# A change to a kernel

A Trainium2 kernel in raw Bass. Each change is traced through the code before it is run; then its result is given, and at the end why.

## The inputs

From the reference program:

~~~python
kernel_name = 'mk_adj_resnorm_d2_adj_r2_8d173a'
~~~

The reference program's inputs, by name, type and shape:

~~~text
x: float32 [64, 128, 256]
adj: int32 [128, 128]
L0_gnn_W_heads: float32 [4, 256, 256]
L0_gnn_a_heads: float32 [4, 512]
L0_gnn_W_out: float32 [1024, 256]
L0_gnn_a_out: float32 [512]
L0_gnn_w1: float32 [256, 256]
L0_gnn_b1: float32 [256]
L0_gnn_w2: float32 [256, 256]
L0_gnn_b2: float32 [256]
L0_gnn_ln_gamma: float32 [256]
L0_gnn_ln_beta: float32 [256]
L1_gnn_Wq: float32 [256, 256]
L1_gnn_bq: float32 [256]
L1_gnn_Wk: float32 [256, 256]
L1_gnn_bk: float32 [256]
L1_gnn_Wv: float32 [256, 256]
L1_gnn_bv: float32 [256]
L1_gnn_Wo: float32 [256, 256]
L1_gnn_bo: float32 [256]
~~~

## The kernel

This version passes the check below. Parts that the changes do not touch are left out, as marked.

~~~python
from contextlib import ExitStack
import concourse.bass as bass
from concourse import mybir
F32 = mybir.dt.float32
F32R = mybir.dt.float32r
BF16 = mybir.dt.bfloat16
I32 = mybir.dt.int32
ALU = mybir.AluOpType
ACT = mybir.ActivationFunctionType
AX = mybir.AxisListType.X
P = 128
F = 256
KC = F // P
G = 2
HA = 4
O1 = HA * F
K1 = O1 // P
HM = 8
DH = F // HM
RT = P // DH
OB = HM // RT
MASKED = -1e11
SLOPE = 0.01
EPS = 1e-5
LAGS = {"X": 0, "A": 1, "B": 2, "D": 3, "C": 4, "E": 5}
LOW = 32
PRODUCTS = [
    ("add_scores_0", "b5", "A", "leaky_0"), ("add_scores_1", "b6", "A", "leaky_1"),
    ("proj", "b7", "E", "y2_ready"), ("qk_scores_0", "d0", "C", "qk_sub_0"), ("qk_scores_1", "d1", "C", "qk_sub_1"),
    ("ffn1", "b4", "D", "hid_high"), ("wh2_0", "b5", "B", "wh2_ready_0"), ("v", "b6", "C", "v_ready"),
    ("ffn2", "b4", "D", "y_ready"), ("wh2_1", "b7", "B", "wh2_ready_1"), ("wh_0", "d0", "A", "wh_ready_0"),
    ("wh_1", "d1", "A", "wh_ready_1"), ("p_t_0", "b5", "A", "p_t_ready_0"), ("p_t_1", "b6", "A", "p_t_ready_1"),
    ("qk_probs_t_0", "d0", "C", "qk_pt_ready_0"), ("f2_t", "b4", "B", "f2_t_ready"), ("gat_0", "d1", "A", "gat_ready_0"),
    ("x1_t", "b7", "D", "x1_t_low"), ("add2_scores", "b4", "B", "leaky2"), ("qk_probs_t_1", "d0", "C", "qk_pt_ready_1"),
    ("q", "b5", "D", "q_ready"), ("mha_t", "b6", "C", "mha_t_low"), ("f_t", "b4", "X", "f_t_low"),
    ("k", "b7", "D", "k_ready"), ("p2_t", "b5", "B", "p2_t_ready"), ("gat_1", "d0", "A", "gat_ready_1"),
    ("gat2", "b4", "B", "gat2_ready"),
]
PLACE = {product: place for product, place, _, _ in PRODUCTS}
class Count:
    def __init__(self, base, step=0, turn=None):
        self.base, self.step, self.turn = base, step, turn
    def first(self, n):
        return self.turn is None and self.base == n
    def plus(self, n):
        return Count(self.base + n, self.step, self.turn)
    def times(self, n):
        return Count(self.base * n, self.step * n, self.turn)
    def half(self):
        return Count(self.base // 2, self.step // 2, self.turn)
    def value(self):
        return self.base if self.turn is None else self.turn * self.step + self.base
def build(nc, x, xT, adj, W_heads, W_headsT, a_heads, W_out, W_outT, a_out, w1, b1, w2, b2, ln_gamma, ln_beta,
          WqT, bq, WkT, bk, WvT, bv, WoT, bo, eye, pick, pick2, out):
    NB = x.shape[0]
    NG = NB // G
    FULL = LAGS["E"] + 3
    TURNS = (NG - FULL) // 2
# ... lines 59 to 61 left out
    with ExitStack() as ctx:
        def sb(name, shape, dt=F32):
            return ctx.enter_context(nc.sbuf_tensor(name, shape, dt))
        def parts(name, shape):
            return [sb(name + "_high", shape, F32R), sb(name + "_low", shape, F32R)]
        wh_w = parts("wh_w", [P, KC, O1])
        wf_w = parts("wf_w", [P, KC, P])
# ... lines 69 to 72 left out
        wk_w = parts("wk_w", [P, KC, F])
# ... lines 74 to 83 left out
        colsum = sb("colsum", [P, F + 2])
        gamma_r = sb("gamma_r", [P, F])
        beta_r = sb("beta_r", [P, F])
        b2_r = sb("b2_r", [P, F])
# ... lines 88 to 90 left out
        bk_c = sb("bk_c", [P, OB])
# ... lines 92 to 95 left out
        x_t = parts("x_t", [P, KC, G, P])
        f_t = sb("f_t", [LOW + 2 * HA, G, P], F32R)
        add_p = sb("add_p", [P, HA, G, P])
        add_max = sb("add_max", [P, HA * G])
        add_sum = sb("add_sum", [P, HA * G])
        add_rec = sb("add_rec", [P, HA * G])
        add_pt = sb("add_pt", [P, HA, G, P])
        wh = sb("wh", [P, G, O1])
        gat_e = sb("gat_e", [P, G, O1])
        gat_g = sb("gat_g", [P, G, O1])
        gat_gp = parts("gat_gp", [P, G, K1, P])
        wh2 = sb("wh2", [P, G, F + 2])
# ... lines 108 to 122 left out
        stats = sb("stats", [P, G, 6])
        mv = sb("mv", [P, G, 2])
# ... lines 125 to 134 left out
        x1_t = parts("x1_t", [P, KC, G, P])
        q_s = sb("q_s", [P, OB, G, P])
        k_s = sb("k_s", [P, OB, G, P])
# ... lines 138 to 143 left out
        mha_t = parts("mha_t", [P, KC, G, P])
# ... lines 145 to 153 left out
        stage_wo = shared[:].rearrange("p (k n) -> p k n", k=K1)
# ... lines 155 to 157 left out
        stage_wot = qk_p[:].rearrange("p a b c d -> p (a b c d)").rearrange("p (oc k) -> p oc k", oc=KC)
# ... lines 159 to 166 left out
        def small_stage(i):
            s = stage_s if i < 4 else stage_s2
            i %= 4
            return s[:, i * KC * F:(i + 1) * KC * F].rearrange("p (k n) -> p k n", k=KC)
        bank = {"d0": ctx.enter_context(nc.psum_tensor("d0", [P, 1024], F32)),
                "d1": ctx.enter_context(nc.psum_tensor("d1", [P, 1024], F32))}
        for name in ("b4", "b5", "b6", "b7"):
            bank[name] = ctx.enter_context(nc.psum_tensor(name, [P, 512], F32))
        def at(product):
            return bank[PLACE[product]]
        by_name = {}
        def sems(names):
            new = {n: ctx.enter_context(nc.semaphore(n)) for n in names.split()}
            by_name.update(new)
            return new
        pe_done = sems("ffn1_done f_t_done qk_scores_done_0 qk_scores_done_1 ffn2_done add_scores_done_0 "
                    "add_scores_done_1 wh2_done_0 wh2_done_1 wh_done_0 wh_done_1 f2_t_done add2_scores_done "
                    "p2_t_done qk_probs_t_done_0 qk_probs_t_done_1 p_t_done_0 p_t_done_1 x1_t_done gat2_done "
                    "gat_done_0 gat_done_1 q_done k_done mha_t_done v_done proj_done")
        act_done = sems("x_t_high hid_ready hid_high f_t_high qk_exp_0 qk_exp_1 add_exp wh_ready_0 wh_ready_1 add2_exp "
                     "p2_t_ready qk_pt_ready_0 qk_pt_ready_1 p_t_ready_0 p_t_ready_1 x1_t_high gat2_exp gat2_high "
                     "slope_0 slope_1 slope2 gat_exp_0 gat_exp_1 q_ready k_ready mha_t_high v_ready gat_high_0 out_ready")
        dve_done = sems("x_t_low hid_low f_t_low qk_max_0 qk_max_1 qk_sub_0 qk_sub_1 y_ready y_stats y_mv "
                     "leaky_0 leaky_1 add_max_ready add_sub y_scaled y_added y1_stats y1_mv wh2_ready_0 wh2_ready_1 "
                     "f2_high f2_low add_sum_ready add_rec_ready add_norm x1_ready f2_t_ready leaky2 "
                     "add2_max_ready add2_sub add2_sum_ready add2_rec_ready add2_norm x1_t_low gat2_ready "
                     "gat2_low qk_sum_ready_0 qk_sum_ready_1 qk_rec_ready_0 qk_rec_ready_1 gat_ready_0 gat_ready_1 "
                     "gat_high_1 mha_t_low y2_ready y2_stats y2_mv")
# ... lines 195 to 197 left out
        x_landed = [ctx.enter_context(nc.semaphore(f"x_landed_{i}")) for i in range(2)]
        xres_landed = [ctx.enter_context(nc.semaphore(f"xres_landed_{i}")) for i in range(2)]
        stored = [ctx.enter_context(nc.semaphore(f"stored_{i}")) for i in range(2)]
# ... lines 201 to 203 left out
        def flat(t, names):
            return t.rearrange(f"p {names} -> p ({names})")
        block = ctx.enter_context(nc.Block())
        def iterations(eng, body):
            def one(it):
                g = {s: it.plus(-lag) for s, lag in LAGS.items()}
                live = {s for s, c in g.items() if it.turn is not None or 0 <= c.base < NG}
                body(g, live, it)
            for i in range(FULL):
                one(Count(i))
            with eng.Fori(0, TURNS) as turn:
                for u in range(2):
                    one(Count(FULL + u, 2, turn))
            for i in range(NG, NG + LAGS["E"]):
                one(Count(i))
# ... lines 219 to 256 left out
        def _(pe):
            def read(product, it):
                ring = [p for p in PRODUCTS if p[1] == PLACE[product]]
                here = [p[0] for p in ring].index(product)
                for back in range(1, 8 * len(ring)):
                    _, _, stage, last_read = ring[(here - back) % len(ring)]
                    before = it.plus((here - back) // len(ring) - LAGS[stage])
                    if it.turn is not None or 0 <= before.base < NG:
                        return by_name[last_read], before.plus(1).value()
                return prepared["wf_parts"], 1
# ... lines 267 to 274 left out
            def split_product(dst, lhs, rhs):
                n = len(lhs[0])
                for k in range(n):
                    for i, (a, b) in enumerate(((0, 0), (0, 1), (1, 0))):
                        mm = pe.matmul(dst, lhs[a][k], rhs[b][k], start=(k == 0 and i == 0),
                                       stop=(k == n - 1 and i == 2))
                return mm
            def chunks(pair, index):
                return [[index(t, k) for k in range(KC)] for t in pair]
            def body(g, live, it):
                X, A, B, D, C, E = [stage in live for stage in "XABDCE"]
# ... lines 286 to 320 left out
                def qk_scores(ob):
                    halves = [at("qk_scores_0"), at("qk_scores_1")]
                    tiles = [halves[r // 2][:, (r % 2) * 512:(r % 2 + 1) * 512] for r in range(RT)]
                    for b in range(G):
                        j = ob * G + b
                        for r in range(RT):
                            rows = slice(r * DH, (r + 1) * DH)
                            mm = pe.matmul(tiles[r][:, j * P:(j + 1) * P], q_s[rows, ob, b, :], k_s[rows, ob, b, :],
                                           start=False, stop=True, skip_group_check=True)
                            if j == OB * G - 1 and r == 1:
                                mm.then_inc(pe_done["qk_scores_done_0"], 1)
                    return mm
# ... lines 333 to 362 left out
                def wh2_product(b):
                    pe.wait_ge(*read(f"wh2_{b}", it))
                    ps = at(f"wh2_{b}")
                    pe.wait_ge(gat_high[b], n_b)
                    pe.wait_ge(pool_done[f"gat_low_{b}"], n_b)
                    mm = split_product(ps[:, 0:F + 2], [[t[:, b, k, :] for k in range(K1)] for t in gat_gp],
                                       [[t[:, k, :] for k in range(K1)] for t in wo_w])
                    mm.then_inc(pe_done[f"wh2_done_{b}"], 1)
# ... lines 371 to 394 left out
                def wh_product(b):
                    pe.wait_ge(*read(f"wh_{b}", it))
                    ps = at(f"wh_{b}")
                    for half in range(2):
                        cols = slice(half * 512, (half + 1) * 512)
                        mm = split_product(ps[:, cols], chunks(x_t, lambda t, k: t[:, k, b, :]),
                                           chunks(wh_w, lambda t, k: t[:, k, cols]))
                    mm.then_inc(pe_done[f"wh_done_{b}"], 1)
# ... lines 403 to 408 left out
                if A:
                    pe.wait_ge(dve_done["add_norm"], n_a)
                    for hp in range(HA // 2):
                        pe.wait_ge(*read(f"p_t_{hp}", it))
                        ps = at(f"p_t_{hp}")
                        for h in range(2):
# ... lines 415 to 420 left out
                def qk_probs_transposed(half):
                    pe.wait_ge(*read(f"qk_probs_t_{half}", it))
                    ps = at(f"qk_probs_t_{half}")
                    pe.wait_ge(pool_done[f"qk_norm_{half}"], n_c)
                    for r in range(2):
                        for j in range(OB * G):
                            c = (r * OB * G + j) * P
                            mm = pe.transpose(ps[:, c:c + P], qk_p[:, 2 * half + r, j // G, j % G, :], ident[:])
                    mm.then_inc(pe_done[f"qk_probs_t_done_{half}"], 1)
                if C:
                    qk_probs_transposed(0)
                if B:
                    pe.wait_ge(*read("f2_t", it))
                    ps = at("f2_t")
                    pe.wait_ge(dve_done["f2_low"], n_b)
                    for b in range(G):
                        mm = pe.transpose(ps[0:4, b * P:(b + 1) * P], f2[:, b, :], ident[:])
                    mm.then_inc(pe_done["f2_t_done"], 1)
                def gat_product(b):
                    pe.wait_ge(act_done["wh_ready_1"], n_a)
                    pe.wait_ge(act_done["p_t_ready_1"], n_a)
                    pe.wait_ge(*read(f"gat_{b}", it))
                    ps = at(f"gat_{b}")
                    for k in range(K1):
                        mm = pe.matmul(ps[:, k * P:(k + 1) * P], wh[:, b, k * P:(k + 1) * P],
                                       add_pt[:, k // KC, b, :], start=True, stop=True)
                    mm.then_inc(pe_done[f"gat_done_{b}"], 1)
                if A:
                    gat_product(0)
                if it.first(1):
                    pe.wait_ge(prepared["out_landed"], 16 * 3)
                    pe.wait_ge(dve_done["leaky_0"], 1)
                    for k in range(K1):
                        for oc in range(KC):
                            mm = pe.matmul(bank["b5"][:, 2 * k:2 * k + 2], stage_wot[:, oc, k * P:(k + 1) * P],
                                           ao_cols[:, oc], start=(oc == 0), stop=(oc == KC - 1))
                    mm.then_inc(prepared["out_scores"], 1)
                if D:
                    pe.wait_ge(*read("x1_t", it))
                    ps = at("x1_t")
                    pe.wait_ge(dve_done["x1_ready"], n_d)
# ... lines 462 to 466 left out
                if B:
                    pe.wait_ge(*read("add2_scores", it))
                    ps = at("add2_scores")
                    pe.wait_ge(dve_done["f2_t_ready"], n_b)
# ... lines 471 to 473 left out
                        pe.matmul(ps[:, b * P:(b + 1) * P], f2_t[:, b, :], pick2_r[:, 0, :], start=False, stop=False,
                                  skip_group_check=True)
                    pe.matmul(ps[:, 0:G * P], pick2_r[:, 1, :], f2_t[:].rearrange("p b n -> p (b n)"),
                              start=False, stop=True, skip_group_check=True).then_inc(pe_done["add2_scores_done"], 1)
                if C:
                    qk_probs_transposed(1)
                def qk_product(name, w):
                    pe.wait_ge(act_done["x1_t_high"], n_d)
                    pe.wait_ge(dve_done["x1_t_low"], n_d)
                    pe.wait_ge(*read(name, it))
                    ps = at(name)
                    for ob in range(OB):
                        mm = split_product(ps[:, ob * F:(ob + 1) * F],
                                           chunks(w, lambda t, k: t[:, k, ob * P:(ob + 1) * P]),
                                           chunks(x1_t, lambda t, k: t[:, k].rearrange("p b n -> p (b n)")))
                    mm.then_inc(pe_done[f"{name}_done"], 1)
                if D:
                    qk_product("q", wq_w)
                if C:
                    pe.wait_ge(*read("mha_t", it))
                    ps = at("mha_t")
                    pe.wait_ge(act_done["qk_pt_ready_1"], n_c)
                    pe.wait_ge(act_done["v_ready"], n_c)
                    for ob in range(OB):
                        for b in range(G):
                            c = (ob * G + b) * P
                            for r in range(RT):
                                mm = pe.matmul(ps[r * DH:(r + 1) * DH, c:c + P], v_s[:, b, ob * RT + r, :],
                                               qk_pt[:, r, ob, b, :], start=True, stop=True)
                    mm.then_inc(pe_done["mha_t_done"], 1)
                if X:
                    pe.wait_ge(*read("f_t", it))
                    ps = at("f_t")
                    pe.wait_ge(act_done["x_t_high"], n_x)
                    pe.wait_ge(dve_done["x_t_low"], n_x)
                    mm = split_product(ps[:, 0:G * P], chunks(wf_w, lambda t, k: t[:, k, :]),
                                       chunks(x_t, lambda t, k: t[:, k].rearrange("p b n -> p (b n)")))
                    mm.then_inc(pe_done["f_t_done"], 1)
                if D:
                    qk_product("k", wk_w)
                if B:
                    pe.wait_ge(*read("p2_t", it))
                    ps = at("p2_t")
                    pe.wait_ge(dve_done["add2_norm"], n_b)
                    for b in range(G):
                        mm = pe.transpose(ps[:, b * P:(b + 1) * P], add2_p[:, b, :], ident[:])
                    mm.then_inc(pe_done["p2_t_done"], 1)
                if A:
                    gat_product(1)
                if B:
                    pe.wait_ge(*read("gat2", it))
                    ps = at("gat2")
                    pe.wait_ge(act_done["p2_t_ready"], n_b)
                    for oc in range(KC):
                        for b in range(G):
# ... lines 529 to 534 left out
        def _(act):
# ... lines 536 to 541 left out
            def body(g, live, it):
                X, A, B, D, C, E = [stage in live for stage in "XABDCE"]
# ... lines 544 to 546 left out
                if A:
                    for hp in range(HA // 2):
                        act.wait_ge(pe_done[f"add_scores_done_{hp}"], n_a)
                        act.activation(flat(add_p[:, 2 * hp:2 * hp + 2], "h b m"), at(f"add_scores_{hp}")[:], ACT.Copy,
                                       scale=SLOPE).then_inc(act_done[f"slope_{hp}"], 1)
# ... lines 552 to 565 left out
                def qk_exp(half):
                    act.wait_ge(dve_done[f"qk_sub_{half}"], n_c)
                    t = qk_p[:, 2 * half:2 * half + 2].rearrange("p r o b m -> p (r o b m)")
                    act.activation(t, t, ACT.Exp, scale=float(DH) ** -0.5).then_inc(act_done[f"qk_exp_{half}"], 1)
# ... lines 570 to 576 left out
                def wh_copy(b):
                    act.wait_ge(pe_done[f"wh_done_{b}"], n_a)
                    a = act.activation(wh[:, b, :], at(f"wh_{b}")[:], ACT.Copy, bias=1.0)
                    a.then_inc(act_done[f"wh_ready_{b}"], 1)
# ... lines 581 to 596 left out
                def qk_probs_copy(half):
                    act.wait_ge(pe_done[f"qk_probs_t_done_{half}"], n_c)
                    act.activation(qk_pt[:, 2 * half:2 * half + 2].rearrange("p r o b m -> p (r o b m)"),
                                   at(f"qk_probs_t_{half}")[:], ACT.Copy).then_inc(act_done[f"qk_pt_ready_{half}"], 1)
# ... lines 601 to 607 left out
                if it.first(0):
# ... lines 609 to 611 left out
                    act.activation(pick_r[:], pick_f, ACT.Copy).then_inc(prepared["idents_ready"], 1)
                    act.activation(pick2_r[:], pick2_f[:], ACT.Copy).then_inc(prepared["idents_ready"], 1)
                    act.wait_ge(prepared["pool_constants"], 5)
                    act.activation(ones_r[:], ones, ACT.Copy).then_inc(prepared["idents_ready"], 1)
                    act.wait_ge(prepared["heads_landed"], 16 * KC)
                    act.activation(flat(wh_w[0][:], "k n"), stage_w, ACT.Copy).then_inc(prepared["wh_high"], 1)
                if D:
                    act.wait_ge(pe_done["x1_t_done"], n_d)
# ... lines 620 to 625 left out
                if A:
                    act.wait_ge(pe_done["gat_done_0"], n_a)
                    act.activation(gat_e[:, 0, :], at("gat_0")[:], ACT.Exp, bias=-1.0).then_inc(act_done["gat_exp_0"], 1)
                if it.first(1):
                    act.wait_ge(prepared["out_scores_copied"], 1)
                    act.activation(wo_w[0][:], stage_wo, ACT.Copy).then_inc(prepared["wo_high"], 1)
                if C:
                    qk_probs_copy(1)
                if B:
                    act.wait_ge(dve_done["add2_sub"], n_b)
                    t = add2_p[:].rearrange("p b m -> p (b m)")
                    act.activation(t, t, ACT.Exp).then_inc(act_done["add2_exp"], 1)
                if A:
                    act.wait_ge(dve_done["gat_ready_0"], n_a)
                    act.activation(flat(gat_gp[0][:, 0], "k n"), gat_g[:, 0], ACT.Copy).then_inc(act_done["gat_high_0"], 1)
                def add_bias(name, dst, bias):
                    act.wait_ge(pe_done[f"{name}_done"], n_d)
                    for ob in range(OB):
                        a = act.activation(dst[:, ob].rearrange("p b n -> p (b n)"), at(name)[:, ob * F:(ob + 1) * F],
                                           ACT.Identity, bias=bias[:, ob:ob + 1])
                    a.then_inc(act_done[f"{name}_ready"], 1)
                if D:
                    add_bias("q", q_s, bq_c)
                if C:
                    act.wait_ge(pe_done["mha_t_done"], n_c)
                    for ob in range(OB):
                        a = act.activation(mha_t[0][:, ob].rearrange("p b n -> p (b n)"), at("mha_t")[:, ob * F:(ob + 1) * F],
                                           ACT.Identity, bias=bv_c[:, ob:ob + 1])
                    a.then_inc(act_done["mha_t_high"], 1)
                if X:
                    act.wait_ge(pe_done["f_t_done"], n_x)
                    act.activation(f_t[:].rearrange("p b n -> p (b n)"), at("f_t")[0:LOW + 2 * HA, 0:G * P], ACT.Copy)\
                        .then_inc(act_done["f_t_high"], 1)
                if D:
                    add_bias("k", k_s, bk_c)
                if B:
                    act.wait_ge(pe_done["p2_t_done"], n_b)
                    act.activation(add2_pt[:].rearrange("p b n -> p (b n)"), at("p2_t")[:, 0:G * P], ACT.Copy)\
                        .then_inc(act_done["p2_t_ready"], 1)
                if A:
                    act.wait_ge(pe_done["gat_done_1"], n_a)
                    act.activation(gat_e[:, 1, :], at("gat_1")[:], ACT.Exp, bias=-1.0).then_inc(act_done["gat_exp_1"], 1)
                if B:
                    act.wait_ge(pe_done["gat2_done"], n_b)
                    act.activation(gat2_e.rearrange("p k b n -> p (k b n)"), at("gat2")[:], ACT.Exp,
                                   bias=-1.0).then_inc(act_done["gat2_exp"], 1)
                if E:
                    par = g["E"].base % 2
# ... lines 674 to 680 left out
                if B:
                    act.wait_ge(dve_done["gat2_ready"], n_b)
                    act.activation(gat2_gp[0][:], gat2_g, ACT.Copy).then_inc(act_done["gat2_high"], 1)
            iterations(act, body)
        @block.gpsimd
        def _(pool):
# ... lines 687 to 695 left out
            def inverse_deviation(var, vare, var_ready, vare_ready, rstd, rstd_ready, n):
                pool.wait_ge(var_ready, n)
                pool.tensor_tensor(vare[:], var, eps[:], ALU.add).then_inc(vare_ready, 1)
                pool.wait_ge(vare_ready, n)
                pool.tensor_tensor(rstd[:], vare[:], power[:], ALU.pow).then_inc(rstd_ready, 1)
            def body(g, live, it):
                A, D, C, E = ("A" in live), ("D" in live), ("C" in live), ("E" in live)
# ... lines 703 to 708 left out
                def qk_normalise(half):
                    pool.wait_ge(act_done[f"qk_exp_{half}"], n_c)
                    pool.wait_ge(dve_done[f"qk_rec_ready_{half}"], n_c)
                    t = qk_p[:, 2 * half:2 * half + 2].rearrange("p r o b m -> p (r o b) m")
                    rec = flat(qk_rec[:, 2 * half:2 * half + 2], "r j")
                    pool.tensor_tensor(t, t, rec.unsqueeze(2).broadcast_to([P, 2 * OB * G, P]), ALU.mult)\
                        .then_inc(pool_done[f"qk_norm_{half}"], 1)
# ... lines 716 to 753 left out
        def _(dve):
# ... lines 755 to 768 left out
            def row_stats(src, stats, ready):
                for b in range(G):
                    d = dve.bn_stats(stats[:, b], src[:, b])
                d.then_inc(ready, 1)
            def mean_variance(mv, stats, ready):
                for b in range(G):
                    d = dve.bn_aggr(mv[:, b], stats[:, b])
                d.then_inc(ready, 1)
            def body(g, live, it):
                X, A, B, D, C, E = [stage in live for stage in "XABDCE"]
# ... lines 779 to 804 left out
                def qk_less_max(half):
                    dve.wait_ge(pe_done[f"qk_scores_done_{half}"], n_c)
                    s3 = at(f"qk_scores_{half}")[:].rearrange("p (j m) -> p j m", m=P)
                    mx = flat(qk_max[:, 2 * half:2 * half + 2], "r j")
                    dve.tensor_reduce(mx, s3, AX, ALU.max).then_inc(dve_done[f"qk_max_{half}"], 1)
                    dve.wait_ge(dve_done[f"qk_max_{half}"], n_c)
                    dve.tensor_tensor(qk_p[:, 2 * half:2 * half + 2].rearrange("p r o b m -> p (r o b) m"), s3,
                                      mx.unsqueeze(2).broadcast_to([P, 2 * OB * G, P]), ALU.subtract)\
                        .then_inc(dve_done[f"qk_sub_{half}"], 1)
                if C:
                    qk_less_max(0)
                if E:
# ... lines 817 to 819 left out
                    dve.tensor_tensor(y2[:, par], at("proj")[:].rearrange("p (b n) -> p b n", b=G), x1b[:, par],
                                      ALU.add).then_inc(dve_done["y2_ready"], 1)
                    dve.wait_ge(dve_done["y2_ready"], n_e)
                    row_stats(y2[:, par], stats2, dve_done["y2_stats"])
                if D:
                    dve.wait_ge(act_done["hid_high"], n_d)
                    dve.tensor_tensor(flat(hid_p[1][:], "k b n"), flat(hid[:], "k b n"),
                                      flat(hid_p[0][:], "k b n").bitcast(F32), ALU.subtract).then_inc(dve_done["hid_low"], 1)
                if A:
                    dve.wait_ge(act_done["add_exp"], n_a)
                    p3 = add_p[:].rearrange("p h b m -> p (h b) m")
                    dve.tensor_reduce(add_sum[:], p3, AX, ALU.add).then_inc(dve_done["add_sum_ready"], 1)
                if C:
                    qk_less_max(1)
                if D:
                    dve.wait_ge(pe_done["ffn2_done"], n_d)
                    dve.tensor_tensor(y[:], at("ffn2")[:].rearrange("p (b n) -> p b n", b=G),
                                      b2_r[:].unsqueeze(1).broadcast_to([P, G, F]), ALU.add).then_inc(dve_done["y_ready"], 1)
                    dve.wait_ge(dve_done["y_ready"], n_d)
                    row_stats(y, stats, dve_done["y_stats"])
                    dve.wait_ge(dve_done["y_stats"], n_d)
                if A:
                    dve.wait_ge(dve_done["add_sum_ready"], n_a)
                    dve.reciprocal(add_rec[:], add_sum[:]).then_inc(dve_done["add_rec_ready"], 1)
                if D:
                    mean_variance(mv, stats, dve_done["y_mv"])
                if A:
                    dve.wait_ge(dve_done["add_rec_ready"], n_a)
                    dve.tensor_tensor(p3, p3, add_rec[:].unsqueeze(2).broadcast_to([P, HA * G, P]), ALU.mult)\
                        .then_inc(dve_done["add_norm"], 1)
                def wh2_values(b):
                    dve.wait_ge(pe_done[f"wh2_done_{b}"], n_b)
                    dve.tensor_tensor(wh2[:, b], at(f"wh2_{b}")[:, 0:F + 2], colsum[:], ALU.subtract)\
                        .then_inc(dve_done[f"wh2_ready_{b}"], 1)
                if B:
                    wh2_values(0)
                def qk_sums(half):
                    dve.wait_ge(act_done[f"qk_exp_{half}"], n_c)
                    t = qk_p[:, 2 * half:2 * half + 2].rearrange("p r o b m -> p (r o b) m")
                    dve.tensor_reduce(flat(qk_sum[:, 2 * half:2 * half + 2], "r j"), t, AX, ALU.add)\
                        .then_inc(dve_done[f"qk_sum_ready_{half}"], 1)
                    dve.wait_ge(dve_done[f"qk_sum_ready_{half}"], n_c)
                    dve.reciprocal(flat(qk_rec[:, 2 * half:2 * half + 2], "r j"), flat(qk_sum[:, 2 * half:2 * half + 2], "r j"))\
                        .then_inc(dve_done[f"qk_rec_ready_{half}"], 1)
                if C:
                    qk_sums(0)
                if D:
                    dve.wait_ge(pool_done["rstd_ready"], n_d)
                    for b in range(G):
                        d = dve.scalar_tensor_tensor(out=y[:, b], in0=y[:, b], scalar=mv[:, b, 0:1], in1=gamma_r[:],
                                                     op0=ALU.subtract, op1=ALU.mult)
# ... lines 871 to 898 left out
                        d = dve.tensor_scalar(x1[:, b], y[:, b], mv1[:, b, 0:1], rstd1[:, b:b + 1],
                                              ALU.subtract, ALU.mult)
                    d.then_inc(dve_done["x1_ready"], 1)
                if B:
                    dve.wait_ge(pe_done["f2_t_done"], n_b)
                    dve.tensor_copy(flat(f2_t[:], "b n"), at("f2_t")[0:4, 0:G * P]).then_inc(dve_done["f2_t_ready"], 1)
                if D:
                    dve.wait_ge(act_done["x1_t_high"], n_d)
                    dve.tensor_tensor(flat(x1_t[1][:], "k b n"), at("x1_t")[:], flat(x1_t[0][:], "k b n").bitcast(F32),
                                      ALU.subtract).then_inc(dve_done["x1_t_low"], 1)
                if X:
                    dve.wait_ge(act_done["x_t_high"], n_x)
                    dve.tensor_tensor(flat(x_t[1][:], "k b n"), x_in[:, g["X"].base % 2], flat(x_t[0][:], "k b n").bitcast(F32),
                                      ALU.subtract).then_inc(dve_done["x_t_low"], 1)
                if B:
                    dve.wait_ge(act_done["slope2"], n_b)
                    p2 = flat(add2_p[:], "b m")
                    dve.tensor_tensor(p2, at("add2_scores")[:, 0:G * P], p2, ALU.max).then_inc(dve_done["leaky2"], 1)
                    dve.wait_ge(dve_done["leaky2"], n_b)
                    dve.tensor_reduce(add2_max[:], add2_p[:], AX, ALU.max).then_inc(dve_done["add2_max_ready"], 1)
                    dve.wait_ge(dve_done["add2_max_ready"], n_b)
                    dve.tensor_tensor(add2_p[:], add2_p[:], add2_max[:].unsqueeze(2).broadcast_to([P, G, P]),
                                      ALU.subtract).then_inc(dve_done["add2_sub"], 1)
                def gat(b):
                    dve.wait_ge(act_done[f"gat_exp_{b}"], n_a)
                    dve.scalar_tensor_tensor(out=gat_g[:, b], in0=gat_e[:, b], scalar=1.0, in1=at(f"gat_{b}")[:],
                                             op0=ALU.min, op1=ALU.max).then_inc(dve_done[f"gat_ready_{b}"], 1)
                if A:
                    gat(0)
                if it.first(1):
                    dve.wait_ge(prepared["out_scores"], 1)
                    dve.tensor_copy(stage_wo[:, :, F:F + 2], bank["b5"][:, 0:2 * K1].rearrange("p (k t) -> p k t", k=K1))\
                        .then_inc(prepared["out_scores_copied"], 1)
                    dve.wait_ge(prepared["wo_high"], 1)
                    dve.tensor_tensor(wo_w[1][:], stage_wo, wo_w[0][:].bitcast(F32), ALU.subtract)\
                        .then_inc(prepared["wo_parts"], 1)
                if B:
                    dve.wait_ge(act_done["add2_exp"], n_b)
                    dve.tensor_reduce(add2_sum[:], add2_p[:], AX, ALU.add).then_inc(dve_done["add2_sum_ready"], 1)
                    dve.wait_ge(dve_done["add2_sum_ready"], n_b)
                    dve.reciprocal(add2_rec[:], add2_sum[:]).then_inc(dve_done["add2_rec_ready"], 1)
                    dve.wait_ge(dve_done["add2_rec_ready"], n_b)
                    dve.tensor_tensor(add2_p[:], add2_p[:], add2_rec[:].unsqueeze(2).broadcast_to([P, G, P]),
                                      ALU.mult).then_inc(dve_done["add2_norm"], 1)
                if X:
                    dve.wait_ge(act_done["f_t_high"], n_x)
                    low = flat(f_t[LOW:LOW + 2 * HA], "b n")
                    dve.tensor_tensor(low, at("f_t")[LOW:LOW + 2 * HA, 0:G * P], low.bitcast(F32), ALU.subtract)\
                        .then_inc(dve_done["f_t_low"], 1)
                if C:
                    dve.wait_ge(act_done["mha_t_high"], n_c)
                    for ob in range(OB):
                        d = dve.scalar_tensor_tensor(out=flat(mha_t[1][:, ob], "b n"), in0=at("mha_t")[:, ob * F:(ob + 1) * F],
                                                     scalar=bv_c[:, ob:ob + 1], in1=flat(mha_t[0][:, ob], "b n").bitcast(F32),
                                                     op0=ALU.add, op1=ALU.subtract)
                    d.then_inc(dve_done["mha_t_low"], 1)
                if A:
                    gat(1)
                    dve.wait_ge(dve_done["gat_ready_1"], n_a)
                    dve.tensor_copy(flat(gat_gp[0][:, 1], "k n"), gat_g[:, 1]).then_inc(dve_done["gat_high_1"], 1)
                if B:
                    dve.wait_ge(act_done["gat2_exp"], n_b)
                    dve.scalar_tensor_tensor(out=flat(gat2_g, "k b n"), in0=flat(gat2_e, "k b n"), scalar=1.0,
                                             in1=at("gat2")[:], op0=ALU.min, op1=ALU.max).then_inc(dve_done["gat2_ready"], 1)
                if B:
                    dve.wait_ge(act_done["gat2_high"], n_b)
                    dve.tensor_tensor(flat(gat2_gp[1][:], "k b n"), flat(gat2_g, "k b n"),
                                      flat(gat2_gp[0][:], "k b n").bitcast(F32), ALU.subtract).then_inc(dve_done["gat2_low"], 1)
            iterations(dve, body)
def kernel(x, adj, L0_gnn_W_heads, L0_gnn_a_heads, L0_gnn_W_out, L0_gnn_a_out, L0_gnn_w1, L0_gnn_b1, L0_gnn_w2,
# ... lines 969 to 979 left out
    def columns(v):
        return np.asarray(v).reshape(-1, P).T
    x_t = np.asarray(x).reshape(-1, G, P, KC, P).transpose(4, 0, 3, 1, 2).reshape(P, -1, KC * G * P)
# ... lines 983 to 995 left out
    for name, a in arrays.items():
        a = np.ascontiguousarray(a)
        feeds[f"in_{name}"] = a
        args[name] = nc.dram_tensor(f"in_{name}", a.shape, mybir.dt.from_np(a.dtype), kind="ExternalInput").ap()
    out = nc.dram_tensor("out_x", tuple(np.shape(x)), F32, kind="ExternalOutput").ap()
# ... lines 1001 to 1003 left out
~~~

## The check

Each version is built for the chip and then run in the instruction-level simulator with its race detector on. The run must end, and the outputs must be finite and agree with the reference within bounds. A version can fail by a data race, a semaphore race, a deadlock, NaN or inf, wrong values, a read of memory that it has not written, or a refusal by the build. The simulator fills memory that was never written with NaN and refuses most reads of bytes that still belong to an earlier tile.

## Change 1, to the kernel above

~~~diff
--- before.py
+++ after.py
@@ -32,8 +32,8 @@
     ("wh_1", "d1", "A", "wh_ready_1"), ("p_t_0", "b5", "A", "p_t_ready_0"), ("p_t_1", "b6", "A", "p_t_ready_1"),
     ("qk_probs_t_0", "d0", "C", "qk_pt_ready_0"), ("f2_t", "b4", "B", "f2_t_ready"), ("gat_0", "d1", "A", "gat_ready_0"),
     ("x1_t", "b7", "D", "x1_t_low"), ("add2_scores", "b4", "B", "leaky2"), ("qk_probs_t_1", "d0", "C", "qk_pt_ready_1"),
-    ("q", "b5", "D", "q_ready"), ("mha_t", "b6", "C", "mha_t_low"), ("f_t", "b4", "X", "f_t_low"),
-    ("k", "b7", "D", "k_ready"), ("p2_t", "b5", "B", "p2_t_ready"), ("gat_1", "d0", "A", "gat_ready_1"),
+    ("f_t", "b5", "X", "f_t_low"), ("q", "b7", "D", "q_ready"), ("mha_t", "b6", "C", "mha_t_low"),
+    ("gat_1", "d0", "A", "gat_ready_1"), ("p2_t", "b5", "B", "p2_t_ready"), ("k", "b4", "D", "k_ready"),
     ("gat2", "b4", "B", "gat2_ready"),
 ]
 PLACE = {product: place for product, place, _, _ in PRODUCTS}
@@ -437,7 +437,7 @@
                         mm = pe.transpose(ps[0:4, b * P:(b + 1) * P], f2[:, b, :], ident[:])
                     mm.then_inc(pe_done["f2_t_done"], 1)
                 def gat_product(b):
-                    pe.wait_ge(act_done["wh_ready_1"], n_a)
+                    pe.wait_ge(act_done[f"wh_ready_{b}"], n_a)
                     pe.wait_ge(act_done["p_t_ready_1"], n_a)
                     pe.wait_ge(*read(f"gat_{b}", it))
                     ps = at(f"gat_{b}")
@@ -477,6 +477,14 @@
                               start=False, stop=True, skip_group_check=True).then_inc(pe_done["add2_scores_done"], 1)
                 if C:
                     qk_probs_transposed(1)
+                if X:
+                    pe.wait_ge(*read("f_t", it))
+                    ps = at("f_t")
+                    pe.wait_ge(act_done["x_t_high"], n_x)
+                    pe.wait_ge(dve_done["x_t_low"], n_x)
+                    mm = split_product(ps[:, 0:G * P], chunks(wf_w, lambda t, k: t[:, k, :]),
+                                       chunks(x_t, lambda t, k: t[:, k].rearrange("p b n -> p (b n)")))
+                    mm.then_inc(pe_done["f_t_done"], 1)
                 def qk_product(name, w):
                     pe.wait_ge(act_done["x1_t_high"], n_d)
                     pe.wait_ge(dve_done["x1_t_low"], n_d)
@@ -501,16 +509,8 @@
                                 mm = pe.matmul(ps[r * DH:(r + 1) * DH, c:c + P], v_s[:, b, ob * RT + r, :],
                                                qk_pt[:, r, ob, b, :], start=True, stop=True)
                     mm.then_inc(pe_done["mha_t_done"], 1)
-                if X:
-                    pe.wait_ge(*read("f_t", it))
-                    ps = at("f_t")
-                    pe.wait_ge(act_done["x_t_high"], n_x)
-                    pe.wait_ge(dve_done["x_t_low"], n_x)
-                    mm = split_product(ps[:, 0:G * P], chunks(wf_w, lambda t, k: t[:, k, :]),
-                                       chunks(x_t, lambda t, k: t[:, k].rearrange("p b n -> p (b n)")))
-                    mm.then_inc(pe_done["f_t_done"], 1)
-                if D:
-                    qk_product("k", wk_w)
+                if A:
+                    gat_product(1)
                 if B:
                     pe.wait_ge(*read("p2_t", it))
                     ps = at("p2_t")
@@ -518,8 +518,8 @@
                     for b in range(G):
                         mm = pe.transpose(ps[:, b * P:(b + 1) * P], add2_p[:, b, :], ident[:])
                     mm.then_inc(pe_done["p2_t_done"], 1)
-                if A:
-                    gat_product(1)
+                if D:
+                    qk_product("k", wk_w)
                 if B:
                     pe.wait_ge(*read("gat2", it))
                     ps = at("gat2")
@@ -638,6 +638,10 @@
                 if A:
                     act.wait_ge(dve_done["gat_ready_0"], n_a)
                     act.activation(flat(gat_gp[0][:, 0], "k n"), gat_g[:, 0], ACT.Copy).then_inc(act_done["gat_high_0"], 1)
+                if X:
+                    act.wait_ge(pe_done["f_t_done"], n_x)
+                    act.activation(f_t[:].rearrange("p b n -> p (b n)"), at("f_t")[0:LOW + 2 * HA, 0:G * P], ACT.Copy)\
+                        .then_inc(act_done["f_t_high"], 1)
                 def add_bias(name, dst, bias):
                     act.wait_ge(pe_done[f"{name}_done"], n_d)
                     for ob in range(OB):
@@ -652,19 +656,15 @@
                         a = act.activation(mha_t[0][:, ob].rearrange("p b n -> p (b n)"), at("mha_t")[:, ob * F:(ob + 1) * F],
                                            ACT.Identity, bias=bv_c[:, ob:ob + 1])
                     a.then_inc(act_done["mha_t_high"], 1)
-                if X:
-                    act.wait_ge(pe_done["f_t_done"], n_x)
-                    act.activation(f_t[:].rearrange("p b n -> p (b n)"), at("f_t")[0:LOW + 2 * HA, 0:G * P], ACT.Copy)\
-                        .then_inc(act_done["f_t_high"], 1)
-                if D:
-                    add_bias("k", k_s, bk_c)
+                if A:
+                    act.wait_ge(pe_done["gat_done_1"], n_a)
+                    act.activation(gat_e[:, 1, :], at("gat_1")[:], ACT.Exp, bias=-1.0).then_inc(act_done["gat_exp_1"], 1)
                 if B:
                     act.wait_ge(pe_done["p2_t_done"], n_b)
                     act.activation(add2_pt[:].rearrange("p b n -> p (b n)"), at("p2_t")[:, 0:G * P], ACT.Copy)\
                         .then_inc(act_done["p2_t_ready"], 1)
-                if A:
-                    act.wait_ge(pe_done["gat_done_1"], n_a)
-                    act.activation(gat_e[:, 1, :], at("gat_1")[:], ACT.Exp, bias=-1.0).then_inc(act_done["gat_exp_1"], 1)
+                if D:
+                    add_bias("k", k_s, bk_c)
                 if B:
                     act.wait_ge(pe_done["gat2_done"], n_b)
                     act.activation(gat2_e.rearrange("p k b n -> p (k b n)"), at("gat2")[:], ACT.Exp,
@@ -829,30 +829,6 @@
                     dve.wait_ge(act_done["add_exp"], n_a)
                     p3 = add_p[:].rearrange("p h b m -> p (h b) m")
                     dve.tensor_reduce(add_sum[:], p3, AX, ALU.add).then_inc(dve_done["add_sum_ready"], 1)
-                if C:
-                    qk_less_max(1)
-                if D:
-                    dve.wait_ge(pe_done["ffn2_done"], n_d)
-                    dve.tensor_tensor(y[:], at("ffn2")[:].rearrange("p (b n) -> p b n", b=G),
-                                      b2_r[:].unsqueeze(1).broadcast_to([P, G, F]), ALU.add).then_inc(dve_done["y_ready"], 1)
-                    dve.wait_ge(dve_done["y_ready"], n_d)
-                    row_stats(y, stats, dve_done["y_stats"])
-                    dve.wait_ge(dve_done["y_stats"], n_d)
-                if A:
-                    dve.wait_ge(dve_done["add_sum_ready"], n_a)
-                    dve.reciprocal(add_rec[:], add_sum[:]).then_inc(dve_done["add_rec_ready"], 1)
-                if D:
-                    mean_variance(mv, stats, dve_done["y_mv"])
-                if A:
-                    dve.wait_ge(dve_done["add_rec_ready"], n_a)
-                    dve.tensor_tensor(p3, p3, add_rec[:].unsqueeze(2).broadcast_to([P, HA * G, P]), ALU.mult)\
-                        .then_inc(dve_done["add_norm"], 1)
-                def wh2_values(b):
-                    dve.wait_ge(pe_done[f"wh2_done_{b}"], n_b)
-                    dve.tensor_tensor(wh2[:, b], at(f"wh2_{b}")[:, 0:F + 2], colsum[:], ALU.subtract)\
-                        .then_inc(dve_done[f"wh2_ready_{b}"], 1)
-                if B:
-                    wh2_values(0)
                 def qk_sums(half):
                     dve.wait_ge(act_done[f"qk_exp_{half}"], n_c)
                     t = qk_p[:, 2 * half:2 * half + 2].rearrange("p r o b m -> p (r o b) m")
@@ -861,7 +837,33 @@
                     dve.wait_ge(dve_done[f"qk_sum_ready_{half}"], n_c)
                     dve.reciprocal(flat(qk_rec[:, 2 * half:2 * half + 2], "r j"), flat(qk_sum[:, 2 * half:2 * half + 2], "r j"))\
                         .then_inc(dve_done[f"qk_rec_ready_{half}"], 1)
-                if C:
+                if C and not A:
+                    qk_sums(0)
+                if C:
+                    qk_less_max(1)
+                if D:
+                    dve.wait_ge(pe_done["ffn2_done"], n_d)
+                    dve.tensor_tensor(y[:], at("ffn2")[:].rearrange("p (b n) -> p b n", b=G),
+                                      b2_r[:].unsqueeze(1).broadcast_to([P, G, F]), ALU.add).then_inc(dve_done["y_ready"], 1)
+                    dve.wait_ge(dve_done["y_ready"], n_d)
+                    row_stats(y, stats, dve_done["y_stats"])
+                    dve.wait_ge(dve_done["y_stats"], n_d)
+                if A:
+                    dve.wait_ge(dve_done["add_sum_ready"], n_a)
+                    dve.reciprocal(add_rec[:], add_sum[:]).then_inc(dve_done["add_rec_ready"], 1)
+                if D:
+                    mean_variance(mv, stats, dve_done["y_mv"])
+                if A:
+                    dve.wait_ge(dve_done["add_rec_ready"], n_a)
+                    dve.tensor_tensor(p3, p3, add_rec[:].unsqueeze(2).broadcast_to([P, HA * G, P]), ALU.mult)\
+                        .then_inc(dve_done["add_norm"], 1)
+                def wh2_values(b):
+                    dve.wait_ge(pe_done[f"wh2_done_{b}"], n_b)
+                    dve.tensor_tensor(wh2[:, b], at(f"wh2_{b}")[:, 0:F + 2], colsum[:], ALU.subtract)\
+                        .then_inc(dve_done[f"wh2_ready_{b}"], 1)
+                if B:
+                    wh2_values(0)
+                if C and A:
                     qk_sums(0)
                 if D:
                     dve.wait_ge(pool_done["rstd_ready"], n_d)
@@ -902,14 +904,14 @@
                 if B:
                     dve.wait_ge(pe_done["f2_t_done"], n_b)
                     dve.tensor_copy(flat(f2_t[:], "b n"), at("f2_t")[0:4, 0:G * P]).then_inc(dve_done["f2_t_ready"], 1)
-                if D:
-                    dve.wait_ge(act_done["x1_t_high"], n_d)
-                    dve.tensor_tensor(flat(x1_t[1][:], "k b n"), at("x1_t")[:], flat(x1_t[0][:], "k b n").bitcast(F32),
-                                      ALU.subtract).then_inc(dve_done["x1_t_low"], 1)
                 if X:
                     dve.wait_ge(act_done["x_t_high"], n_x)
                     dve.tensor_tensor(flat(x_t[1][:], "k b n"), x_in[:, g["X"].base % 2], flat(x_t[0][:], "k b n").bitcast(F32),
                                       ALU.subtract).then_inc(dve_done["x_t_low"], 1)
+                if D:
+                    dve.wait_ge(act_done["x1_t_high"], n_d)
+                    dve.tensor_tensor(flat(x1_t[1][:], "k b n"), at("x1_t")[:], flat(x1_t[0][:], "k b n").bitcast(F32),
+                                      ALU.subtract).then_inc(dve_done["x1_t_low"], 1)
                 if B:
                     dve.wait_ge(act_done["slope2"], n_b)
                     p2 = flat(add2_p[:], "b m")
@@ -932,6 +934,11 @@
                     dve.wait_ge(prepared["wo_high"], 1)
                     dve.tensor_tensor(wo_w[1][:], stage_wo, wo_w[0][:].bitcast(F32), ALU.subtract)\
                         .then_inc(prepared["wo_parts"], 1)
+                if X:
+                    dve.wait_ge(act_done["f_t_high"], n_x)
+                    low = flat(f_t[LOW:LOW + 2 * HA], "b n")
+                    dve.tensor_tensor(low, at("f_t")[LOW:LOW + 2 * HA, 0:G * P], low.bitcast(F32), ALU.subtract)\
+                        .then_inc(dve_done["f_t_low"], 1)
                 if B:
                     dve.wait_ge(act_done["add2_exp"], n_b)
                     dve.tensor_reduce(add2_sum[:], add2_p[:], AX, ALU.add).then_inc(dve_done["add2_sum_ready"], 1)
@@ -940,11 +947,6 @@
                     dve.wait_ge(dve_done["add2_rec_ready"], n_b)
                     dve.tensor_tensor(add2_p[:], add2_p[:], add2_rec[:].unsqueeze(2).broadcast_to([P, G, P]),
                                       ALU.mult).then_inc(dve_done["add2_norm"], 1)
-                if X:
-                    dve.wait_ge(act_done["f_t_high"], n_x)
-                    low = flat(f_t[LOW:LOW + 2 * HA], "b n")
-                    dve.tensor_tensor(low, at("f_t")[LOW:LOW + 2 * HA, 0:G * P], low.bitcast(F32), ALU.subtract)\
-                        .then_inc(dve_done["f_t_low"], 1)
                 if C:
                     dve.wait_ge(act_done["mha_t_high"], n_c)
                     for ob in range(OB):
~~~

### Trace

1. Hunks in order.
 - PRODUCTS: `f_t` b4→b5, `q` b5→b7, `k` b7→b4; `gat_1` stays in d0 but is listed earlier.
 - `gat_product`: `wh_ready_1` becomes `wh_ready_{b}`.
 - PE: `f_t` moves up to after `qk_probs_transposed(1)`; `gat_product(1)` now precedes `p2_t`; `k` follows `p2_t`.
 - ACT: `f_t_high` moves to after `gat_high_0`; `gat_exp_1` precedes `p2_t_ready`; `k` follows.
 - DVE: `qk_sums(0)` is split on `A`; `x_t_low` goes before `x1_t_low`; `f_t_low` goes after `wo_parts`, before the `add2_exp` wait.

2. New rings.
 - b4: ffn1, ffn2, f2_t, add2_scores, k, gat2.
 - b5: add_scores_0, wh2_0, p_t_0, f_t, p2_t.
 - b7: proj, wh2_1, x1_t, q.
 - d0: qk_scores_0, wh_0, qk_probs_t_0, qk_probs_t_1, gat_1.
 In the printed PE order, b4 has f2_t, add2_scores, k, gat2; b5 has p_t_0, f_t, p2_t; b7 has x1_t, q. The lists agree with issue order there.

3. Does weakening the `gat_0` wait lose `wh_ready_1`? `gat_0` sits in d1 behind `wh_1`, so `read("gat_0", it)` returns `wh_ready_1` with the same count. `gat_1` still names `wh_ready_1`. Both `wh` halves are safe.

4. `q` in b7: `read` steps back to `x1_t`, giving `x1_t_low`, which `qk_product` also awaits. `k` in b4: back one is `add2_scores`, giving `leaky2`; in a middle trip (it = 6, B group 4) that is `leaky2` >= 5. `gat2` then awaits `k_ready`, posted on ACT before `gat2_exp`. No cycle arises.

5. `qk_sums(0)` without A: it awaits `qk_exp_0`, which needs only `qk_sub_0`, issued before by `qk_less_max(0)`. Between the two branches exactly one runs per live C. In the fixed loop A is always live, so the old position holds there.

6. Bank b5 has one user absent from PRODUCTS: at `it.first(1)`, PE runs `pe.matmul(bank["b5"][:, 2 * k:2 * k + 2], ...)` for k = 0..7, filling columns 0..15, and posts `out_scores`. DVE reads them with `dve.tensor_copy(stage_wo[:, :, F:F + 2], bank["b5"][:, 0:2 * K1]...)` and posts `out_scores_copied`. Which b5 product follows on PE, and what holds it back?

7. Before the change, at it = 1, live stages are X (group 1) and A (group 0). `q` is D and `p2_t` is B, neither live, so nothing later in that trip wrote b5. The next b5 writer was `add_scores_0` at it = 2, scoring the `f_t` of group 1, whose `f_t_low` DVE issued after the copy.

8. After the change, at it = 1, D, B and C blocks are skipped, so `f_t` comes straight after the out-score matmuls. It runs `split_product(ps[:, 0:G * P], ...)` on b5 columns 0..255, covering 0..15. Its waits:
 - `read("f_t", 1)`: back one is `p_t_0`, stage A, group 1−1 = 0, so `p_t_ready_0` >= 1. `gat_0` already awaited `p_t_ready_1`, so this brings no delay.
 - `x_t_high` >= 2 and `x_t_low` >= 2.

9. Could `x_t_low` carry the order? On DVE at it = 1, `x_t_low` is issued before `gat(0)`, and `gat(0)` before the copy. Reaching 2 says nothing about the copy. `x_t_high` cannot either: its line is left out, but DVE awaits it before `x_t_low`, hence before the copy; if ACT issued it after its `out_scores_copied` wait, there would be a cycle. PE itself never awaits `out_scores_copied` in the printed text between the two writers.

10. Timing: DVE awaits `gat_exp_0` (a 1024-column Exp) and runs `gat(0)` before the copy. PE needs only 16 tiny matmuls before `f_t`. So the first `start=True` matmul of `f_t` most likely lands before or during the copy. TensorE matmuls keep program order among themselves, but the Trainium skill's PSUM page says engines touching one bank and quadrant need a semaphore between them; a TensorE write against a VectorE read is a collision.

11. Anything failing sooner? At it = 0 only X lives; `f_t` finds no live predecessor and awaits `prepared["wf_parts"]`. On ACT, `f_t_high` at it = 1 follows `gat_ready_0` and `wo_high`; DVE's `f_t_low` follows `wo_parts`. All make progress, so no hang precedes it. If undetected, `stage_wo` columns F and F+1 would hold `f_t` sums, giving wrong values, but the race comes first.

12. Forecast: the unordered pair in b5 at it = 1, PE's `f_t` write against DVE's out-score copy, exists on every schedule. The race detector should report it.

Verdict before the run: it fails with a data race (chance of passing: 4 in 100).

### Result

The version failed with a data race.

~~~text
PsumBankConflict: PSUM bank conflict (core 0): DVE READ(b5) and the earlier PE WRITE(b5) both use PSUM bank 5, partitions 0-31, and nothing orders them: the earlier instruction is PE instruction #94 and engine DVE is only synchronized with PE instructions through #88.
Prior Instruction I-294 :  PE Matmult out=[dt.float32@b5_set:[[512, 128], [1, 256]]] in=[dt.float32r@x_t_high_set+256:[[512, 128], [1, 256]], dt.float32r@wf_w_low_set+128:[[256, 128], [1, 128]]] start_tensor_calc=False stop_tensor_calc=True tile_size=(128, 128) tile_position=(0, 0)  update:S[f_t_done]++1
Current Instruction I-4567 : DVE TensorCopy wait:S[out_scores]>=1 out=[dt.float32@shared_set+256:[[2064, 128], [258, 8], [1, 2]]] in=[dt.float32@b5_set:[[512, 128], [1, 16]]]  update:S[out_scores_copied]++1
~~~

## Trying a fix

Steps 8 to 10 found this fault. PE #94, posting `f_t_done`, is the sixth and last `f_t` matmul; the DVE TensorCopy posting `out_scores_copied` is synchronized only through #88. PE needs a wait on that copy before `f_t` writes b5 at it = 1.

~~~diff
--- before.py
+++ after.py
@@ -480,4 +480,6 @@
                 if X:
                     pe.wait_ge(*read("f_t", it))
+                    if it.first(1):
+                        pe.wait_ge(prepared["out_scores_copied"], 1)
                     ps = at("f_t")
                     pe.wait_ge(act_done["x_t_high"], n_x)
~~~

The wait puts all six `f_t` matmuls after DVE's read of b5. PE posts `out_scores` and `gat_done_0` earlier, so the copy, behind `gat(0)`, needs nothing that PE issues later in the trip, and no cycle shows. `it.first(1)` is false inside the fixed loop, and waiting changes no count. The remaining risk is a second fault in the reordered banks, or in a left-out preparation that borrows one of them. Chance of passing: 88 in 100.

The patched version passed the check.

The pass confirms that one wait on `out_scores_copied` gives the pair its order and that the trips still finish. It is a cure: every other line of the change stays. At it = 1 `f_t` now comes after `gat(0)` and the copy. The wait could as well stand right after the post of `out_scores`. The reordered products were tested only together, and the patched version was not run on a chip.

## Why change 1 failed

The rule is on the Trainium skill's PSUM page: two engines on one bank and quadrant need a semaphore between them, whatever the addresses. Before the change no live product followed the out-score matmuls in b5 at it = 1, and `add_scores_0` at it = 2 was likely held by `f_t_low`; that wait is left out. The change could go wrong on a chip too, as timing alone decides: a collision, or `f_t` sums in `stage_wo`, hence `wo_w`.

The trace in hindsight. Step 8 decided it, with step 9 closing the waits that might have ordered the pair. Recounting bears out the 16 score columns inside the 256 of `f_t`, and `leaky2` >= 5 for B group 4. Step 7's protection of the passing kernel rests on left-out PE lines, as does the count `x_t_high` >= 2. Step 10's timing was a guess; the message settles it for the simulator, where the PE write came first. Steps 4 and 11 found no cycle, and the patched version ran to its end.

To carry over. When a product moves to another PSUM bank, look for one-time setup uses of that bank outside the ring table. Trace the first trips, where stages that are not live let the moved product follow the setup use directly, and check that it is ordered after the setup's last reader, by a wait of its own or through other waits.
